# A change to a kernel

A Trainium2 kernel in raw Bass. Each change is traced through the code before it is run; then its result is given, and at the end why.

## The inputs

From the reference program:

~~~python
kernel_name = 'mk_cond_seq_d1_seqx_r2_d9c5c8'
~~~

The reference program's inputs, by name, type and shape:

~~~text
x: float32 [2, 2048, 512]
cond_1024: float32 [2, 512]
L0_cond_Wc: float32 [512, 3072]
L0_cond_bc: float32 [3072]
L0_cond_Wq: float32 [512, 512]
L0_cond_bq: float32 [512]
L0_cond_Wk: float32 [512, 512]
L0_cond_bk: float32 [512]
L0_cond_Wv: float32 [512, 512]
L0_cond_bv: float32 [512]
L0_cond_Wo: float32 [512, 512]
L0_cond_bo: float32 [512]
L0_cond_W1: float32 [512, 2048]
L0_cond_b1: float32 [2048]
L0_cond_W2: float32 [2048, 512]
L0_cond_b2: float32 [512]
~~~

## The kernel

This version passes the check below. Parts that the changes do not touch are left out, as marked.

~~~python
import concourse.bass as bass
from concourse import mybir
from contextlib import ExitStack
F32 = mybir.dt.float32
F32R = mybir.dt.float32r
ALU = mybir.AluOpType
ACT = mybir.ActivationFunctionType
AX = mybir.AxisListType
P = 128
B, S, H = 2, 2048, 512
NH = 16
DH = H // NH
# ... lines 13 to 15 left out
HPG = P // DH
G = NH // HPG
TOK = 512
TT = TOK // P
NBLK = B * S // TOK
BPB = S // TOK
# ... lines 22 to 25 left out
N_IT = B * G * BPB
# ... lines 27 to 29 left out
N_TILES = N_IT * NKT
N_BLOCKS = N_TILES // 2
N_QUADS = N_TILES // 4
# ... lines 33 to 41 stand in the diff
SCALE_MSA, SHIFT_MSA, SCALE_MLP, SHIFT_MLP = 0, KT, 2 * KT, 3 * KT
G_MSA, GBO, G_MLP, GB2 = range(4)
# ... lines 44 to 48 left out
class Shared:
    def __init__(self, nc, ctx):
        def sb(name, shape):
            return ctx.enter_context(nc.sbuf_tensor(name, shape, F32))
        self.ident = sb("ident", [P, P])
        self.ones = sb("ones", [P, P])
# ... lines 55 to 65 stand in the diff
    def __init__(self, nc, ctx):
        def sb(name, shape, dt=F32):
            return ctx.enter_context(nc.sbuf_tensor(name, shape, dt))
        self.space = [Space(nc, ctx, f"late{n}") for n in range(7)]
        self.wo = sb("wo", [P, KT, H])
# ... lines 71 to 78 stand in the diff
        self.y_normed, self.last_normed, self.y_stored = sem("y_normed"), sem("last_normed"), sem("y_stored")
        self.y_taken, self.d_taken, self.small_ready = sem("y_taken"), sem("d_taken"), sem("small_ready")
        self.inv_stored, self.inv_in = sem("inv_stored"), sem("inv_in")
class Feed:
    def __init__(self, nc, ctx, sh, late):
        def sb(name, shape, dt=F32):
            return ctx.enter_context(nc.sbuf_tensor(name, shape, dt))
        def sem(name):
            return ctx.enter_context(nc.semaphore(name))
        self.wo_raw, self.wo_hi, self.wo_lo = sh.space[1].plain, sh.space[2].parts, late.space[0].parts
        self.first_y, self.first_y_hi, self.first_y_lo = late.space[1].plain, late.space[3].parts, sh.space[0].parts
        self.xb = [sh.space[1].plain, late.space[2].plain]
        self.first_gated = self.xn = late.wo
# ... lines 92 to 102 stand in the diff
        self.norm_step, self.stats_seen, self.stats_ready = sem("norm_step2"), sem("stats_seen2"), sem("stats_ready2")
# ... lines 104 to 120 left out
def project(nc, sh, late, x, c, Wc, bc, Wq, bq, Wk, bk, Wv, bv, b1, bo, b2):
    with ExitStack() as ctx:
        def sb(name, shape, dt=F32):
            return ctx.enter_context(nc.sbuf_tensor(name, shape, dt))
        def pb(name, shape):
            return ctx.enter_context(nc.psum_tensor(name, shape, F32))
        def sem(name):
            return ctx.enter_context(nc.semaphore(name))
        rows = sb("rows", [ROWS, P])
        c_silu = sb("c_silu", [P, KT, P // KT])
# ... lines 131 to 136 stand in the diff
        wc = [t.plain for t in late.space[0:2]]
        bc_wide = late.space[2].plain
        xb = [t.plain for t in late.space[3:5]]
# ... lines 140 to 154 left out
        g_bank = pb("g_bank", [P, H])
        m_bank = [c_bank, g_bank]
# ... lines 157 to 159 left out
        wc_in = [sem(f"wc_in{n}") for n in range(6)]
# ... lines 161 to 167 stand in the diff
        w_hi_ready, wk_hi_ready, w_split = sem("w_hi_ready"), sem("wk_hi_ready"), [sem(f"w_split{n}") for n in range(3)]
# ... lines 169 to 198 left out
        def _(sp):
# ... lines 200 to 220 left out
            def store(k, i, q, load_next):
                for m in range(N_QK):
                    dst = (sh.q_parts, sh.k_parts)[m % 2]
                    group, tok = sp.snap(k // BPB * G + m // 2), sp.snap(k % BPB * TOK)
# ... lines 225 to 246 left out
            for k in range(NBLK - 1):
# ... lines 248 to 253 left out
                    load_km(k - BPB + 2)
# ... lines 255 to 263 stand in the diff
                sp.wait_ge(s, 1 + 16 * NBLK * TT // 2)
# ... lines 265 to 295 left out
        def _(v):
            steps = [0]
            def after(ins):
                steps[0] += 1
                ins.then_inc(dve, 1)
                v.wait_ge(dve, steps[0])
# ... lines 302 to 348 left out
            def mod_columns(e, column):
                v.wait_ge(g_done, RESULTS[e] + 1)
                part = PARTS[e]
                for b in range(B):
                    last = v.tensor_tensor(sh.mod[:, b, column:column + KT], g_bank[:, :].rearrange("p (t b) -> p b t", t=H // 2)[:, b, 0:KT],
                                           sh.vecs[:, ROW_BC + part * KT:ROW_BC + (part + 1) * KT], ALU.add)
                last.then_inc(g_taken, 1)
            def gate(e, b):
# ... lines 357 to 364 stand in the diff
                elif e == 3:
                    mod_columns(e, SCALE_MLP)
                else:
                    gate(e, b)
# ... lines 369 to 380 left out
            def early(n):
# ... lines 382 to 384 left out
                else:
                    i, j = EARLY[n]
                    c, hs = j // (HPG * TT), j % (HPG * TT)
# ... lines 388 to 553 left out
def maxima_at(i, s):
    return [(1 + g // N_MAX, g % N_MAX) for g in range(maxima_issued(i, s), maxima_issued(i, s + 1)) if 1 + g // N_MAX < N_IT]
def row_at(i, s):
# ... lines 557 to 565 stand in the diff
        uses = []
        for i in range(N_IT):
            for s in range(N_SC):
                uses += [("max", j, n) for j, n in maxima_at(i, s)]
                if row_at(i, s):
# ... lines 571 to 577 stand in the diff
        for at, use in enumerate(uses):
            reader = "scalar" if use[0] == "sum" else "vector"
            counts[reader] += 1
            self.bank[use], self.count[use] = at % self.BANKS, counts[reader]
# ... lines 582 to 588 stand in the diff
    with ExitStack() as ctx:
        def sb(name, shape, dt=F32):
            return ctx.enter_context(nc.sbuf_tensor(name, shape, dt))
        def pb(name, shape):
            return ctx.enter_context(nc.psum_tensor(name, shape, F32))
        def sem(name):
            return ctx.enter_context(nc.semaphore(name))
        keys = [t.parts for t in key_spaces(sh, late)] + [sb("keys7", [STACK + 1, HPG, TOK], F32R)]
# ... lines 597 to 608 stand in the diff
        ring = MaxRing()
        last_banks = [m_bank[n] for n in ring.last_banks()]
# ... lines 611 to 614 left out
# ... lines 615 to 633 stand in the diff
        def quad_done(c):
            return quad_folded[c % 2], 16 * (c // 2 + 1)
        block = ctx.enter_context(nc.Block())
        @block.sync
        def _(sp):
# ... lines 639 to 654 left out
            def iteration(i):
                group, qt = i // BPB, i % BPB
# ... lines 657 to 664 left out
                if i == N_IT - BPB:
                    sp.dma_start(feed.wo_raw[:, :, :], Wo.rearrange("(t p) n -> p t n", p=P)).then_inc(feed.wo_in, 16)
                    for g in range(G):
                        sp.dma_start(feed.first_y[:, g, :], sh.y_cols[g, :, 0:TOK]).then_inc(feed.y_in[g], 16)
# ... lines 669 to 672 left out
                if qt == BPB - 1 and more_groups:
                    next_v(i, 2)
# ... lines 675 to 680 stand in the diff
            sp.dma_start(feed.xb[0][:, :, :], x[0, 0:TOK, :].rearrange("(t p) d -> p t d", p=P)).then_inc(feed.x_in[0], 16)
            sp.wait_ge(feed.y_split, G)
            sp.dma_start(feed.w1_first[:, :, :], W1[:, 0:MLP // 4].rearrange("(t p) n -> p t n", p=P)).then_inc(feed.w1_in[0], 16)
            sp.wait_ge(s_done, N_SC * (N_IT - 1) + N_SC // BPB)
            sp.dma_start(feed.w2_first[:, :, :], W2[0:MLP // 4, :].rearrange("(j p) n -> p j n", p=P)).then_inc(feed.w2_in[0], 16)
        @block.gpsimd
        def _(pool):
# ... lines 688 to 696 left out
# ... lines 697 to 704 stand in the diff
                pool.wait_ge(p_done, HPG * (4 * c + 1) + hs.stop)
# ... lines 706 to 720 stand in the diff
                pool.wait_ge(first_ready, 2 * c + 2)
                pool.wait_ge(second_ready, 2 * c + 2)
                accumulate(first_home(c)[:, :, :], second_home(c)[:, :, :]).then_inc(quad_folded[c % 2], 16)
            def fold_half(h):
                pool.wait_ge(*quad_done(2 * h))
# ... lines 726 to 733 stand in the diff
# ... lines 734 to 737 left out
            WO_LO_AT = (LAST_QUAD - 6, LAST_QUAD - 5, LAST_QUAD - 4, LAST_QUAD - 3)
# ... lines 739 to 748 stand in the diff
                    first_pair(c, PAIR[0])
                if c % 2 == 1 and 3 <= c <= LAST_QUAD + 1:
                    fold_half((c - 3) // 2)
                if 1 <= c <= LAST_QUAD:
# ... lines 753 to 760 stand in the diff
                if c == LAST_QUAD + 2:
# ... lines 762 to 792 stand in the diff
                    act.wait_ge(inv_in, 16 * i)
                act.dma_start(sh.inv_rows, inv_small[:, :]).then_inc(inv_stored, 16)
            def load_inv(i):
                act.wait_ge(inv_stored, 16 * (i + 1))
                if i:
                    act.wait_ge(y_normed, i)
                act.dma_start(inv[:, :], sh.inv_rows.rearrange("h (a n) -> h a n", a=1).broadcast_to([HPG, DH, TOK])).then_inc(inv_in, 16)
# ... lines 800 to 806 stand in the diff
            def bias_first_y(g):
                act.wait_ge(feed.y_in[g], 16)
                act.activation(feed.first_y_hi[:, g, :], feed.first_y[:, g, :], ACT.Identity, bias=sh.vecs[:, ROW_BV + g:ROW_BV + g + 1])
                act.activation(feed.first_y[:, g, :], feed.first_y[:, g, :], ACT.Identity, bias=sh.vecs[:, ROW_BV + g:ROW_BV + g + 1]).then_inc(feed.y_biased, 1)
            def modulate_first(t):
                act.wait_ge(feed.t_done, t + 1)
                act.wait_ge(feed.xm_split, t + 1)
                act.activation(feed.xm[:, t, :], last_banks[t % 2][:, :], ACT.Identity, scale=sh.mod[:, 0, SCALE_MLP + t:SCALE_MLP + t + 1],
                               bias=sh.mod[:, 0, SHIFT_MLP + t:SHIFT_MLP + t + 1]).then_inc(feed.t_taken, 1)
            SPARE = (3, 7, 9, 11)
            def slot_free(tile):
                c, r = tile // 4, tile % 4
                act.wait_ge(av_done, tile + 1)
                if r == 0:
                    act.wait_ge(*firsts(c))
                if r == 2:
                    act.wait_ge(second_ready, 2 * c + 2)
# ... lines 824 to 847 stand in the diff
                        bias_first_y(SPARE.index(t))
                    if i == N_IT - 1 and t in (12, 14):
                        modulate_first(t - 12)
                        modulate_first(t - 11)
            take_y(N_IT - 1)
            take_last_sums()
        @block.vector
        def _(v):
            def maximum(i, n):
                c, hs = n // (HPG * TT), n % (HPG * TT)
                v.wait_ge(m_done, ring.count["max", i, n])
                v.tensor_reduce(part_max[:, i % 2, hs, c:c + 1], m_bank[ring.bank["max", i, n]][:, :], AX.X, ALU.max).then_inc(m_taken, 1)
            def negative(i):
                v.wait_ge(m_taken, ring.count["max", i, N_MAX - 1])
                v.tensor_reduce(neg_max[:, :], part_max[:, i % 2, :, :], AX.X, ALU.max, negate=True).then_inc(neg_ready, 1)
            def as_row(i):
                v.wait_ge(m_done, ring.count["row", i])
                if i:
                    v.wait_ge(row_in[(i - 1) % 2], 16 * ((i - 1) // 2 + 1))
# ... lines 867 to 887 stand in the diff
                v.wait_ge(feed.x1_step, t + 1)
                v.bn_stats(feed.stats[:, t, :], feed.xb[0][:, t, :]).then_inc(feed.norm_step, 1)
# ... lines 890 to 902 left out
            def first_w1_hi(j):
                v.wait_ge(feed.w1_in[0], 16)
                v.wait_ge(s_done, N_SC * (N_IT - 1) + 2 * N_SC // BPB)
                v.tensor_copy(feed.w1_hi(j), feed.w1_first[:, :, j * P:(j + 1) * P]).then_inc(feed.w1_hi_ready, 1)
            def first_split(t):
# ... lines 908 to 910 left out
# ... lines 911 to 920 stand in the diff
                                    probs[:, (4 * c + 1) % RING, hs, :], ALU.add).then_inc(last_first_ready, 1)
            for i in range(N_IT - 1):
                for s in range(N_SC):
                    for j, n in maxima_at(i, s):
                        maximum(j, n)
                        if n == N_MAX - 1:
# ... lines 927 to 935 stand in the diff
# ... lines 936 to 939 left out
# ... lines 940 to 945 stand in the diff
            first_split(0)
            first_split(1)
# ... lines 948 to 954 stand in the diff
                after = ring.free_after[use]
                if after is not None:
                    pe.wait_ge({"vector": m_taken, "scalar": d_taken}[after[0]], after[1])
# ... lines 958 to 981 left out
            def times_v(tile):
# ... lines 983 to 985 left out
                if t == 0 and i:
                    pe.wait_ge(y_taken, i)
                pe.wait_ge(p_done, HPG * (tile + 1))
                for h in range(HPG):
                    last = pe.matmul(y_bank[h * DH:(h + 1) * DH, :], vs[:, t, h * DH:(h + 1) * DH], probs[:, tile % RING, h, :],
# ... lines 991 to 1015 stand in the diff
                t, r = divmod(n, 3 * G)
# ... lines 1017 to 1027 stand in the diff
                y, w = ((feed.first_y_hi, feed.wo_hi), (feed.first_y_hi, feed.wo_lo), (feed.first_y_lo, feed.wo_hi))[part]
                last = pe.matmul(last_banks[(0, 2, 3, 1)[t]][:, :], y[:, g, s], w[:, g, :], start=r == 0, stop=r == 3 * G - 1)
# ... lines 1030 to 1047 left out
            for i in range(N_IT):
                pe.wait_ge(row_in[i % 2], 16 * (i // 2 + 1))
                for t in range(NKT):
                    for h in range(HPG):
# ... lines 1052 to 1057 left out
                        if i == N_IT - 1 and 0 <= n < 3 * G * TT:
                            first_out(n)
                            first_out(n + 1)
                    if i == N_IT - 1 and t in (11, 13):
                        first_transposes(t - 11)
# ... lines 1063 to 1077 stand in the diff
            return ctx.enter_context(nc.sbuf_tensor(name, shape, dt))
        def pb(name, shape):
            return ctx.enter_context(nc.psum_tensor(name, shape, F32))
        def sem(name):
            return ctx.enter_context(nc.semaphore(name))
# ... lines 1083 to 1087 left out
        xb, xn, xm, xm_hi, xm_lo = feed.xb, feed.xn, feed.xm, feed.xm_hi, feed.xm_lo
        stats, mv, var_eps, rstd, neg_half = feed.stats, feed.mv, feed.var_eps, feed.rstd, feed.neg_half
# ... lines 1090 to 1095 stand in the diff
        wo_bank = [o_bank, t_bank]
        w1_in, w2_in, y_in, x_in = feed.w1_in, feed.w2_in, feed.y_in, feed.x_in
        stored = [sem(f"stored{q}") for q in range(2)]
        y_biased, y_split, x_biased, wo_done, wo_taken, x1_step = feed.y_biased, feed.y_split, feed.x_biased, feed.wo_done, feed.wo_taken, feed.x1_step
# ... lines 1100 to 1105 left out
        x_blocks = x.rearrange("b (n t p) d -> (b n) p t d", t=TT, p=P)
# ... lines 1107 to 1113 stand in the diff
                group, tok = k // BPB * G, k % BPB * TOK
                sp.wait_ge(late.y_stored, 16 * (BPB * (group + G - 1) + k % BPB + 1))
                for g in range(G):
                    sp.dma_start(yb[:, g, :], sh.y_cols[group + g, :, tok:tok + TOK]).then_inc(y_in[g], 16)
            def load_w1(c):
                sp.dma_start(w1_raw[c][:, :, :], W1[:, c * MLP // 4:(c + 1) * MLP // 4].rearrange("(t p) n -> p t n", p=P)).then_inc(w1_in[c], 16)
# ... lines 1120 to 1132 stand in the diff
                load_w1(c)
                load_w2(c)
            def body(k, i, q, load_next):
                if load_next:
# ... lines 1137 to 1142 stand in the diff
                    sp.wait_ge(late.last_normed, 1)
                    store_y(N_IT - 1)
                for t in range(TT):
                    sp.wait_ge(out_ready, TT * k + t + 1)
                    sp.dma_start(out_blocks[k, t], xb[q][:, t, :]).then_inc(stored[q], 16)
# ... lines 1148 to 1158 left out
        def _(pool):
            for s, n in ((h_split, 2), (down_done, 2), (acc_taken, 4)):
# ... lines 1161 to 1167 stand in the diff
                pool.tensor_tensor(xb[q][:, t, :], xb[q][:, t, :], gate(b, GBO), ALU.add).then_inc(x_biased, 1)
            def root(k):
                pool.wait_ge(stats_ready, k + 1)
# ... lines 1171 to 1176 stand in the diff
                pool.wait_ge(w1_hi_ready, n + 1)
# ... lines 1178 to 1182 left out
            def body(k, i, q, b, has_next):
                for j in range(MT):
                    n = MT * k + j
                    if has_next or j < MT - 2:
# ... lines 1187 to 1196 stand in the diff
                        if j == 8:
                            root(k + 1)
                        if 9 <= j < 9 + TT:
                            bias_x1(k + 1, 1 - q, b, j - 9)
# ... lines 1201 to 1207 left out
        def _(v):
# ... lines 1209 to 1213 left out
            def residual(k, q, b, t):
                n = TT * k + t
                bank = wo_bank[t % 2]
# ... lines 1217 to 1231 left out
            def normalise(k, q):
                v.wait_ge(rstd_ready, k + 1)
                for t in range(TT):
                    last = v.tensor_scalar(xn[:, t, :], xb[q][:, t, :], mv[:, t, 0:1], rstd[:, t:t + 1], ALU.subtract, ALU.mult)
                last.then_inc(xn_ready, 1)
# ... lines 1237 to 1248 left out
            def split_h(n, j):
                v.wait_ge(up_taken, 2 + n + 1)
                v.wait_ge(down_done, n + 1)
                v.tensor_copy(h_hi[:, j % 2, :], h[:, j % 2, :]).then_inc(h_hi_step, 1)
# ... lines 1253 to 1258 stand in the diff
            def result(k, q):
                v.wait_ge(x1_biased, TT * (k + 1))
                v.wait_ge(acc_taken, 4 + TT * (k + 1))
                for t in range(TT):
                    v.tensor_tensor(xb[q][:, t, :], xb[q][:, t, :], gated[:, t, :], ALU.add).then_inc(out_ready, 1)
# ... lines 1264 to 1270 left out
            def body(k, q, b, next_b, has_next):
# ... lines 1272 to 1298 left out
# ... lines 1299 to 1309 stand in the diff
# ... lines 1310 to 1318 left out
        def _(act):
# ... lines 1320 to 1325 left out
            def modulate(k, b, t):
                act.wait_ge(t_done, KT * k + t + 1)
                act.wait_ge(xm_split, KT * k + t + 1)
                act.activation(xm[:, t, :], t_bank[:, :], ACT.Identity,
                               scale=sh.mod[:, bass.ds(b, 1), SCALE_MLP + t].rearrange("p a -> p (a)"),
                               bias=sh.mod[:, bass.ds(b, 1), SHIFT_MLP + t].rearrange("p a -> p (a)")).then_inc(t_taken, 1)
# ... lines 1332 to 1415 left out
        sh = Shared(nc, ctx)
        late = Late(nc, ctx)
        project(nc, sh, late, x, cond, Wc, bc, Wq, bq, Wk, bk, Wv, bv, b1, bo, b2)
        feed = Feed(nc, ctx, sh, late)
# ... lines 1420 to 1436 left out
~~~

## The check

Each version is built for the chip and then run in the instruction-level simulator with its race detector on. The run must end, and the outputs must be finite and agree with the reference within bounds. A version can fail by a data race, a semaphore race, a deadlock, NaN or inf, wrong values, a read of memory that it has not written, or a refusal by the build. The simulator fills memory that was never written with NaN and refuses most reads of bytes that still belong to an earlier tile.

## Change 1, to the kernel above

~~~diff
--- before.py
+++ after.py
@@ -33,9 +33,8 @@
 QPI = NKT // 4
 LAST_QUAD = N_QUADS - QPI
 RING = 5
-HALF_QUADS = 2
-LAST_HALF = LAST_QUAD // HALF_QUADS
-HPI = QPI // HALF_QUADS
+LAST = N_IT - 1
+HALVES = 4
 EARLY_LEAD, LEAD, BEFORE = 12, 20, 3
 ROW_BC, ROW_BQ, ROW_BK, ROW_BV, ROW_B1, ROW_C = 0, 6 * KT, 7 * KT, 8 * KT, 9 * KT, 9 * KT + MT
 ROWS = ROW_C + B * KT
@@ -55,11 +54,11 @@
         self.vecs = sb("vecs", [P, ROWS])
         self.bq_scaled = sb("bq_scaled", [P, KT])
         self.mod = sb("mod", [P, B, 4 * KT])
-        self.gates = sb("gates", [P, B, 4, H])
         self.space = [Space(nc, ctx, f"space{n}") for n in range(3)]
         self.q_parts = nc.dram_tensor("q_parts", [B * G, P, 2, S], F32, kind="Internal").ap()
         self.k_parts = nc.dram_tensor("k_parts", [B * G, P, 2, S], F32, kind="Internal").ap()
         self.v_rows = nc.dram_tensor("v_rows", [B * S, H], F32, kind="Internal").ap()
+        self.gate_rows = nc.dram_tensor("gate_rows", [P, B * 4, H], F32, kind="Internal").ap()
         self.inv_rows = nc.dram_tensor("inv_rows", [HPG, TOK], F32, kind="Internal").ap()
         self.y_cols = nc.dram_tensor("y_cols", [B * G, P, S], F32, kind="Internal").ap()
 class Late:
@@ -71,8 +70,8 @@
         self.part_max = sb("part_max", [P, 2, HPG * TT, BPB])
         self.neg_max = sb("neg_max", [P, HPG * TT])
         self.neg_max_row = sb("neg_max_row", [HPG * TT, P], F32R)
-        self.y_buf, self.d_raw, self.inv = sb("y_buf", [P, 2, TOK]), sb("d_raw", [P, HPI, TOK]), sb("inv", [P, TOK])
-        self.d_small, self.d_total = sb("d_small", [P, HPI, HPG * TOK // P]), sb("d_total", [P, HPG * TOK // P])
+        self.y_buf, self.d_raw, self.inv = sb("y_buf", [P, 3, TOK]), sb("d_raw", [P, 2, TOK]), sb("inv", [P, TOK])
+        self.d_small = sb("d_small", [P, HPG * TOK // P])
         self.inv_small = sb("inv_small", [P, HPG * TOK // P])
         def sem(name):
             return ctx.enter_context(nc.semaphore(name))
@@ -92,11 +91,13 @@
         self.xm, self.xm_hi, self.xm_lo = late.space[6].plain, late.space[3].parts, sh.space[0].parts
         self.w1_first, self.w2_first = late.space[1].plain, late.space[4].plain
         self.w1_parts = late.space[5].parts
+        self.first_gates = sb("first_gates", [P, 2, H])
         self.stats, self.mv = sb("stats2", [P, TT, 6]), sb("mv2", [P, TT, 2])
         self.var_eps, self.rstd, self.neg_half = sb("var_eps2", [P, TT]), sb("rstd2", [P, TT]), sb("neg_half2", [P, TT])
         self.bank = [ctx.enter_context(nc.psum_tensor(f"shared_bank{n}", [P, TOK], F32)) for n in range(MaxRing.BANKS)]
         self.w1_in, self.w2_in = [sem(f"w1_in{c}") for c in range(4)], [sem(f"w2_in{c}") for c in range(4)]
         self.y_in, self.x_in = [sem(f"y_in{g}") for g in range(G)], [sem(f"x2_in{q}") for q in range(2)]
+        self.gates_in = sem("gates_in")
         self.wo_in, self.wo_hi_ready, self.wo_split, self.half_ready = sem("wo_in"), sem("wo_hi_ready"), sem("wo_split"), sem("half_ready")
         self.y_biased, self.y_split = sem("y_biased"), sem("y_split")
         self.x_biased, self.wo_done, self.wo_taken, self.x1_step = sem("x_biased"), sem("wo_done"), sem("wo_taken"), sem("x1_step")
@@ -131,6 +132,7 @@
         select = sb("select", [P, B])
         select_wide = sb("select_wide", [P, B, P])
         c_part = sb("c_part", [P, 2, H])
+        gates = sb("gates", [P, B * 4, H])
         w_raw = [t.plain[:, :, :] for t in sh.space]
         w_hi = sb("w_hi", [P, 3, KT, H], F32R)
         w_lo = sb("w_lo", [P, 3, KT, H], F32R)
@@ -161,7 +163,7 @@
         x_in = [sem(f"x_in{n}") for n in range(2)]
         const_ready, rows_t, vecs_ready = sem("const_ready"), sem("rows_t"), sem("vecs_ready")
         km_early, qm_early = [sem(f"km_early{c}") for c in range(BPB)], [sem(f"qm_early{u}") for u in range(2)]
-        next_in, ones_early = sem("next_in"), sem("ones_early")
+        next_in, ones_early, gates_stored = sem("next_in"), sem("ones_early"), sem("gates_stored")
         em_done, em_taken, early_neg = sem("em_done"), sem("em_taken"), sem("early_neg")
         silu_ready, select_ready = sem("silu_ready"), sem("select_ready")
         c_done, c_taken, g_done, g_taken = sem("c_done"), sem("c_taken"), sem("g_done"), sem("g_taken")
@@ -255,9 +257,11 @@
                 if k == NBLK - 2:
                     sp.wait_ge(g_taken, LAST_RESULT)
                     load_early(qm[1], sh.q_parts, Q_PARTS, 1, qm_early[1])
+                    sp.dma_start(sh.gate_rows, gates[:, :, :]).then_inc(gates_stored, 16)
             store(NBLK - 1, NBLK // 2 - 1, 1, False)
             sp.wait_ge(next_in, 16)
             sp.wait_ge(ones_early, BPB)
+            sp.wait_ge(gates_stored, 16)
             for s in qk_stored:
                 sp.wait_ge(s, 1 + 16 * NBLK * N_QK // 4)
             for s in v_stored:
@@ -357,8 +361,8 @@
                 wide, gate, bias = ((0, G_MSA, GBO), (1, G_MLP, GB2))[e - 4]
                 v.wait_ge(wide_in, 16 * 4)
                 v.wait_ge(g_done, RESULTS[e] + b + 1)
-                after(v.tensor_tensor(sh.gates[:, b, gate, :], g_bank[:, :], bc_wide[:, wide, :], ALU.add))
-                v.tensor_tensor(sh.gates[:, b, bias, :], sh.gates[:, b, gate, :], bc_wide[:, 2 + wide, :], ALU.mult).then_inc(g_taken, 1)
+                after(v.tensor_tensor(gates[:, 4 * b + gate, :], g_bank[:, :], bc_wide[:, wide, :], ALU.add))
+                v.tensor_tensor(gates[:, 4 * b + bias, :], gates[:, 4 * b + gate, :], bc_wide[:, 2 + wide, :], ALU.mult).then_inc(g_taken, 1)
             def result(e, b):
                 if e == 2:
                     mod_columns(e, SHIFT_MLP)
@@ -557,9 +561,9 @@
     return i + 1 < N_IT and maxima_issued(i, s) <= N_MAX * (i + 1) + BEFORE - 1 < maxima_issued(i, s + 1)
 def due_sums(b):
     if b >= N_BLOCKS - 3:
-        first = LAST_HALF + b - (N_BLOCKS - 3)
-        return (first - 1, first) if first == LAST_HALF else (first,)
-    return ((b - 9) // 4,) if b >= 9 and b % 4 == 1 else ()
+        first = LAST + b - (N_BLOCKS - 3)
+        return (first - 1, first) if first == LAST else (first,)
+    return ((b - 16) // 8,) if b >= 16 and b % 8 == 0 else ()
 class MaxRing:
     BANKS = 4
     def __init__(self):
@@ -571,7 +575,7 @@
                     uses.append(("row", i + 1))
                 b, within = divmod(N_SC * i + s, 2 * HPG)
                 if within == 2 * HPG - 1:
-                    uses += [("sum", u) for u in due_sums(b) if u <= LAST_HALF]
+                    uses += [("sum", u) for u in due_sums(b) if u <= LAST]
         self.bank, self.count, self.free_after = {}, {}, {}
         counts = {"vector": 0, "scalar": 0}
         after = []
@@ -582,7 +586,7 @@
             after.append((reader, counts[reader]))
             self.free_after[use] = after[at - self.BANKS] if at >= self.BANKS else None
     def last_banks(self):
-        held = [self.bank["sum", LAST_HALF + n] for n in (-2, -1, 0)]
+        held = [self.bank["sum", LAST + n] for n in (-2, -1, 0)]
         unused, = set(range(self.BANKS)) - set(held)
         return [unused, *held]
 def attend(nc, sh, late, feed, x, Wo, W1, W2):
@@ -597,12 +601,12 @@
         queries = [t.parts for t in query_spaces(sh, late)]
         vs = sb("vs", [P, NKT, P])
         probs = sb("probs", [P, RING, HPG, TOK])
-        half_sum = [sb(f"half_sum{n}", [P, HPG, TOK]) for n in range(3)]
+        half_sum = [sb(f"half_sum{n}", [P, HPG, TOK]) for n in range(HALVES)]
         first_sum = [sb(f"first_sum{n}", [P, HPG, TOK]) for n in range(2)]
         second_sum = [sb("second_sum0", [P, HPG, TOK]), late.wo]
         part_max, neg_max, neg_max_row = late.part_max, late.neg_max, late.neg_max_row
         y_buf, d_raw, inv = late.y_buf, late.d_raw, late.inv
-        d_small, d_total, inv_small = late.d_small, late.d_total, late.inv_small
+        d_small, inv_small = late.d_small, late.inv_small
         s_bank = [pb(f"s_bank{n}", [P, TOK]) for n in range(3)]
         y_bank = pb("y_bank", [P, TOK])
         m_bank = feed.bank
@@ -615,19 +619,18 @@
         ones_row = sem("ones_row")
         s_done, p_done, av_done, d_done = sem("s_done"), sem("p_done"), sem("av_done"), sem("d_done")
         first_ready, second_ready, last_first_ready = sem("first_ready"), sem("second_ready"), sem("last_first_ready")
-        quad_folded, half_folded = [sem(f"quad_folded{n}") for n in range(2)], sem("half_folded")
+        last_third_ready = sem("last_third_ready")
+        quad_folded, half_folded, whole_folded = [sem(f"quad_folded{n}") for n in range(2)], sem("half_folded"), sem("whole_folded")
         y_taken, d_taken, y_normed, small_ready = late.y_taken, late.d_taken, late.y_normed, late.small_ready
-        d_moved, d_summed = sem("d_moved"), sem("d_summed")
+        d_moved = sem("d_moved")
         inv_stored, inv_in, y_stored = late.inv_stored, late.inv_in, late.y_stored
         m_done, m_taken, neg_ready = sem("m_done"), sem("m_taken"), sem("neg_ready")
         PAIR = (slice(0, HPG // 2), slice(HPG // 2, HPG))
         def first_home(c):
             if c >= LAST_QUAD:
-                return (half_sum[2], first_sum[0], first_sum[1], half_sum[2])[c - LAST_QUAD]
-            return half_sum[c // 2 % 3] if c % 2 == 0 else first_sum[c // 2 % 2]
+                return (half_sum[3], half_sum[2], first_sum[0], second_sum[0])[c - LAST_QUAD]
+            return half_sum[c // 2 % HALVES] if c % 2 == 0 else first_sum[c // 2 % 2]
         def second_home(c):
-            if c >= LAST_QUAD:
-                return (second_sum[0], half_sum[0], second_sum[0], half_sum[1])[c - LAST_QUAD]
             return second_sum[c % 2]
         def firsts(c):
             return (first_ready, 2 * c + 2) if c < LAST_QUAD else (last_first_ready, 2 * (c - LAST_QUAD) + 2)
@@ -675,6 +678,7 @@
                     next_v(i, 3)
             for c in range(BPB):
                 load_v(0, c)
+            sp.dma_start(feed.first_gates[:, :, :], sh.gate_rows[:, 0:2, :]).then_inc(feed.gates_in, 16)
             for i in range(N_IT - 1):
                 iteration(i)
             sp.wait_ge(feed.wo_split, KT)
@@ -697,8 +701,12 @@
             pool.wait_ge(feed.half_ready, 1)
             def first_free(c):
                 h = c // 2
-                if c % 2 == 0 and h >= 3:
-                    pool.wait_ge(d_done, h - 2)
+                if c % 2 == 0 and h >= HALVES:
+                    old = h - HALVES
+                    if old % 2 == 0:
+                        pool.wait_ge(d_done, old // 2 + 1)
+                    else:
+                        pool.wait_ge(whole_folded, 16 * (old // 2 + 1))
                 if c % 2 == 1 and h >= 2:
                     pool.wait_ge(half_folded, 16 * (h - 1))
             def first_pair(c, hs):
@@ -706,15 +714,22 @@
                 pool.tensor_tensor(first_home(c)[:, hs, :], probs[:, 4 * c % RING, hs, :],
                                    probs[:, (4 * c + 1) % RING, hs, :], ALU.add).then_inc(first_ready, 1)
             def second_pair(c):
-                if c < LAST_QUAD + 1:
-                    if c >= 2:
-                        pool.wait_ge(*quad_done(c - 2))
-                else:
-                    pool.wait_ge(d_done, LAST_HALF + (-1, 1, 0)[c - LAST_QUAD - 1])
+                if c >= 2:
+                    pool.wait_ge(*quad_done(c - 2))
                 for hs in PAIR:
                     pool.wait_ge(p_done, HPG * (4 * c + 3) + hs.stop)
                     pool.tensor_tensor(second_home(c)[:, hs, :], probs[:, (4 * c + 2) % RING, hs, :],
                                        probs[:, (4 * c + 3) % RING, hs, :], ALU.add).then_inc(second_ready, 1)
+            def last_adds(c):
+                home, q = first_home(c), c - LAST_QUAD
+                for n, hs in enumerate(PAIR):
+                    pool.wait_ge(last_first_ready, 2 * q + n + 1)
+                    pool.wait_ge(p_done, HPG * (4 * c + 2) + hs.stop)
+                    pool.tensor_tensor(home[:, hs, :], home[:, hs, :], probs[:, (4 * c + 2) % RING, hs, :], ALU.add).then_inc(last_third_ready, 1)
+                for n, hs in enumerate(PAIR):
+                    pool.wait_ge(last_third_ready, 2 * q + n + 1)
+                    pool.wait_ge(p_done, HPG * (4 * c + 3) + hs.stop)
+                    pool.tensor_tensor(home[:, hs, :], home[:, hs, :], probs[:, (4 * c + 3) % RING, hs, :], ALU.add).then_inc(second_ready, 1)
             def accumulate(onto, what):
                 return pool.dma_start(onto.rearrange("p h n -> p (h n)"), what.rearrange("p h n -> p (h n)"), accum_op=ALU.add)
             def fold_quad(c):
@@ -726,8 +741,9 @@
                 pool.wait_ge(*quad_done(2 * h + 1))
                 accumulate(first_home(2 * h)[:, :, :], first_home(2 * h + 1)[:, :, :]).then_inc(half_folded, 16)
             def first_bias(t):
+                pool.wait_ge(feed.gates_in, 16)
                 pool.wait_ge(feed.x_in[0], 16)
-                pool.tensor_tensor(feed.xb[0][:, t, :], feed.xb[0][:, t, :], sh.gates[:, 0, GBO, :], ALU.add).then_inc(feed.x_biased, 1)
+                pool.tensor_tensor(feed.xb[0][:, t, :], feed.xb[0][:, t, :], feed.first_gates[:, GBO, :], ALU.add).then_inc(feed.x_biased, 1)
             def first_root():
                 pool.wait_ge(feed.stats_ready, 1)
                 pool.tensor_tensor(feed.rstd[:, :], feed.var_eps[:, :], feed.neg_half[:, :], ALU.pow).then_inc(feed.rstd_ready, 1)
@@ -739,10 +755,13 @@
             def wo_low(t):
                 pool.wait_ge(feed.wo_hi_ready, t + 1)
                 pool.tensor_tensor(feed.wo_lo[:, t, :], feed.wo_raw[:, t, :], feed.wo_hi[:, t, :].bitcast(F32), ALU.subtract).then_inc(feed.wo_split, 1)
+            def fold_whole(i):
+                pool.wait_ge(half_folded, 16 * (2 * i + 2))
+                accumulate(half_sum[2 * i % HALVES][:, :, :], half_sum[(2 * i + 1) % HALVES][:, :, :]).then_inc(whole_folded, 16)
             def normalise(i):
                 pool.wait_ge(y_taken, i + 1)
                 pool.wait_ge(inv_in, 16 * (i + 1))
-                pool.tensor_tensor(y_buf[:, i % 2, :], y_buf[:, i % 2, :], inv[:, :], ALU.mult).then_inc(y_normed, 1)
+                pool.tensor_tensor(y_buf[:, i % 3, :], y_buf[:, i % 3, :], inv[:, :], ALU.mult).then_inc(y_normed, 1)
             for c in range(N_QUADS):
                 if c < LAST_QUAD:
                     first_free(c)
@@ -753,8 +772,10 @@
                     fold_quad(c - 1)
                 if c < LAST_QUAD:
                     first_pair(c, PAIR[1])
-                if c % QPI == QPI - 2 and c // QPI >= 2:
-                    normalise(c // QPI - 2)
+                if c % QPI == QPI - 2 and 1 <= c // QPI < LAST:
+                    fold_whole(c // QPI - 1)
+                if c % QPI == QPI - 2 and c // QPI >= 3:
+                    normalise(c // QPI - 3)
                 if c == LAST_QUAD:
                     for t in range(TT):
                         first_bias(t)
@@ -762,31 +783,33 @@
                     first_root()
                     first_w1_lo(0)
                     first_w1_lo(1)
-                second_pair(c)
+                if c < LAST_QUAD:
+                    second_pair(c)
+                else:
+                    last_adds(c)
                 if c in WO_LO_AT:
                     wo_low(WO_LO_AT.index(c))
         @block.scalar
         def _(act):
             def take_y(i):
                 act.wait_ge(av_done, NKT * (i + 1))
-                if i >= 2:
-                    act.wait_ge(y_stored, 16 * (i - 1))
-                act.activation(y_buf[:, i % 2, :], y_bank[:, :], ACT.Copy).then_inc(y_taken, 1)
-            def take_sum(h):
-                act.wait_ge(d_done, h + 1)
-                if h >= HPI and h % HPI == 0:
-                    act.wait_ge(d_moved, 16 * h)
-                act.activation(d_raw[:, h % HPI, :], m_bank[ring.bank["sum", h]][:, :], ACT.Copy).then_inc(d_taken, 1)
+                if i >= 3:
+                    act.wait_ge(y_stored, 16 * (i - 2))
+                act.activation(y_buf[:, i % 3, :], y_bank[:, :], ACT.Copy).then_inc(y_taken, 1)
+            def take_sum(i):
+                act.wait_ge(d_done, i + 1)
+                if i:
+                    act.wait_ge(d_moved, 16 * i)
+                act.activation(d_raw[:, 0, :], m_bank[ring.bank["sum", i]][:, :], ACT.Copy).then_inc(d_taken, 1)
             def take_last_sums():
-                act.wait_ge(d_done, LAST_HALF + QPI)
-                act.wait_ge(d_moved, 16 * LAST_HALF)
-                act.activation(d_raw[:, 0, :], m_bank[ring.bank["sum", LAST_HALF]][:, :], ACT.Copy).then_inc(d_taken, 1)
+                act.wait_ge(d_done, LAST + QPI)
+                act.wait_ge(d_moved, 16 * LAST)
+                act.activation(d_raw[:, 0, :], m_bank[ring.bank["sum", LAST]][:, :], ACT.Copy).then_inc(d_taken, 1)
             def move_sums(i):
-                act.wait_ge(d_taken, HPI * (i + 1))
+                act.wait_ge(d_taken, i + 1)
                 if i:
                     act.wait_ge(small_ready, i)
-                for q in range(HPI):
-                    act.dma_start(d_small[:, q, :], d_raw[0:P:DH, q, :]).then_inc(d_moved, 16)
+                act.dma_start(d_small[:, :], d_raw[0:P:DH, 0, :]).then_inc(d_moved, 16)
             def store_inv(i):
                 act.wait_ge(small_ready, i + 1)
                 if i:
@@ -800,7 +823,7 @@
             def store_y(i):
                 group, tok = i // BPB, i % BPB * TOK
                 act.wait_ge(y_normed, i + 1)
-                act.dma_start(sh.y_cols[group, :, tok:tok + TOK], y_buf[:, i % 2, :]).then_inc(y_stored, 16)
+                act.dma_start(sh.y_cols[group, :, tok:tok + TOK], y_buf[:, i % 3, :]).then_inc(y_stored, 16)
             def wo_high(t):
                 act.wait_ge(feed.wo_in, 16)
                 act.activation(feed.wo_hi[:, t, :], feed.wo_raw[:, t, :], ACT.Copy).then_inc(feed.wo_hi_ready, 1)
@@ -824,24 +847,33 @@
             for i in range(N_IT):
                 for t in range(NKT):
                     tile = NKT * i + t
-                    if t == 2 and i:
+                    if t == 3 and i:
                         take_y(i - 1)
-                    if tile >= 20 and tile % 8 == 4 and (tile - 20) // 8 < LAST_HALF:
-                        take_sum((tile - 20) // 8)
+                    if t == 2 and i >= 2:
+                        take_sum(i - 2)
+                    if t == 12 and i == LAST:
+                        take_sum(LAST - 1)
                     for h in range(HPG):
                         act.wait_ge(s_done, HPG * tile + h + 1)
                         if h == 0 and tile >= RING:
                             slot_free(tile - RING)
                         act.activation(probs[:, tile % RING, h, :], s_bank[(HPG * tile + h) % 3][:, :], ACT.Exp).then_inc(p_done, 1)
-                    if i >= 2:
+                    if i >= 3:
                         if t == 1:
-                            store_inv(i - 2)
+                            store_inv(i - 3)
                         if t == 5:
-                            load_inv(i - 2)
+                            load_inv(i - 3)
                         if t == 13:
-                            store_y(i - 2)
-                    if i and t == 13:
-                        move_sums(i - 1)
+                            store_y(i - 3)
+                    if i >= 2 and t == 7:
+                        move_sums(i - 2)
+                    if i == LAST:
+                        if t == 11:
+                            store_inv(LAST - 2)
+                        if t == 13:
+                            move_sums(LAST - 1)
+                        if t == 15:
+                            load_inv(LAST - 2)
                     if i == N_IT - 3 and t in SPARE:
                         wo_high(SPARE.index(t))
                     if i == N_IT - 2 and t in SPARE:
@@ -867,21 +899,20 @@
                 v.tensor_copy(neg_max_row[:, :], m_bank[ring.bank["row", i]][0:HPG * TT, 0:P]).then_inc(m_taken, 1)
             INVERT_AT = 3
             def invert_small(i):
-                v.wait_ge(d_moved, 16 * HPI * (i + 1))
-                v.tensor_reduce(d_total[:, :], d_small[:, :, :].rearrange("p q a -> p a q"), AX.X, ALU.add).then_inc(d_summed, 1)
-                v.wait_ge(d_summed, i + 1)
+                v.wait_ge(d_moved, 16 * (i + 1))
                 if i:
                     v.wait_ge(inv_stored, 16 * i)
-                v.reciprocal(inv_small[:, :], d_total[:, :]).then_inc(small_ready, 1)
+                v.reciprocal(inv_small[:, :], d_small[:, :]).then_inc(small_ready, 1)
             def first_y_low(g):
                 v.wait_ge(s_done, N_SC * (N_IT - 1))
                 v.wait_ge(feed.y_biased, g + 1)
                 v.tensor_tensor(feed.first_y_lo[:, g, :], feed.first_y[:, g, :], feed.first_y_hi[:, g, :].bitcast(F32),
                                 ALU.subtract).then_inc(feed.y_split, 1)
             def first_residual(t):
+                v.wait_ge(feed.gates_in, 16)
                 v.wait_ge(*quad_done(LAST_QUAD - 1))
                 v.wait_ge(feed.wo_done, 1 + t + 1)
-                v.tensor_tensor(feed.first_gated[:, t, :], last_banks[(0, 2, 3, 1)[t]][:, :], sh.gates[:, 0, G_MSA, :], ALU.mult).then_inc(feed.wo_taken, 1)
+                v.tensor_tensor(feed.first_gated[:, t, :], last_banks[(0, 2, 3, 1)[t]][:, :], feed.first_gates[:, G_MSA, :], ALU.mult).then_inc(feed.wo_taken, 1)
                 v.wait_ge(feed.wo_taken, 1 + t + 1)
                 v.wait_ge(feed.x_biased, t + 1)
                 v.tensor_tensor(feed.xb[0][:, t, :], feed.xb[0][:, t, :], feed.first_gated[:, t, :], ALU.add).then_inc(feed.x1_step, 1)
@@ -911,10 +942,14 @@
                 v.tensor_tensor(feed.xm_lo[:, t, :], feed.xm[:, t, :], feed.xm_hi[:, t, :].bitcast(F32), ALU.subtract).then_inc(feed.xm_split, 1)
             def last_first(q):
                 c = LAST_QUAD + q
-                if q % 3 == 0:
-                    v.wait_ge(d_done, LAST_HALF - 2 + q)
+                if q == 0:
+                    v.wait_ge(whole_folded, 16 * (LAST - 1))
+                elif q == 1:
+                    v.wait_ge(d_done, LAST - 1)
+                elif q == 2:
+                    v.wait_ge(half_folded, 16 * (LAST_QUAD // 2 - 1))
                 else:
-                    v.wait_ge(half_folded, 16 * (LAST_HALF - 2 + q))
+                    v.wait_ge(*quad_done(LAST_QUAD - 2))
                 for hs in PAIR:
                     v.wait_ge(p_done, HPG * (4 * c + 1) + hs.stop)
                     v.tensor_tensor(first_home(c)[:, hs, :], probs[:, 4 * c % RING, hs, :],
@@ -927,9 +962,9 @@
                             negative(j)
                     if row_at(i, s):
                         as_row(i + 1)
-                    if s == INVERT_AT and i >= 2:
-                        invert_small(i - 2)
-            invert_small(N_IT - 3)
+                    if s == INVERT_AT and i >= 3:
+                        invert_small(i - 3)
+            invert_small(LAST - 3)
             for g in range(G):
                 first_y_low(g)
             last_first(0)
@@ -940,6 +975,7 @@
             first_residual(3)
             first_variance()
             first_normalise()
+            invert_small(LAST - 2)
             last_first(2)
             first_w1_hi(0)
             first_w1_hi(1)
@@ -948,7 +984,7 @@
             last_first(3)
             first_split(2)
             first_split(3)
-            invert_small(N_IT - 2)
+            invert_small(LAST - 1)
         @block.tensor
         def _(pe):
             def bank_free(use):
@@ -991,25 +1027,27 @@
                                      start=(t == 0), stop=(t == NKT - 1))
                 last.then_inc(av_done, 1)
             def add_up(u, h, part, start, stop):
-                bank = m_bank[ring.bank["sum", min(u, LAST_HALF)]]
+                bank = m_bank[ring.bank["sum", min(u, LAST)]]
                 return pe.matmul(bank[h * DH:(h + 1) * DH, :], sh.ones[:, 0:DH], part, start=start, stop=stop)
             def sums(u):
-                if u <= LAST_HALF:
+                if u <= LAST:
                     bank_free(("sum", u))
-                if u in (LAST_HALF - 1, LAST_HALF):
-                    pe.wait_ge(feed.wo_taken, 1 + 2 + u - (LAST_HALF - 1))
-                if u < LAST_HALF:
-                    pe.wait_ge(half_folded, 16 * (u + 1))
+                if u in (LAST - 1, LAST):
+                    pe.wait_ge(feed.wo_taken, 1 + 2 + u - (LAST - 1))
+                if u < LAST - 1:
+                    pe.wait_ge(whole_folded, 16 * (u + 1))
                     for h in range(HPG):
-                        last = add_up(u, h, first_home(2 * u)[:, h, :], True, True)
+                        last = add_up(u, h, half_sum[2 * u % HALVES][:, h, :], True, True)
+                elif u == LAST - 1:
+                    pe.wait_ge(half_folded, 16 * (2 * u + 2))
+                    for h in range(HPG):
+                        add_up(u, h, half_sum[2 * u % HALVES][:, h, :], True, False)
+                        last = add_up(u, h, half_sum[(2 * u + 1) % HALVES][:, h, :], False, True)
                 else:
-                    c = LAST_QUAD + u - LAST_HALF
-                    pe.wait_ge(*firsts(c))
-                    for h in range(HPG):
-                        add_up(u, h, first_home(c)[:, h, :], c == LAST_QUAD, False)
+                    c = LAST_QUAD + u - LAST
                     pe.wait_ge(second_ready, 2 * c + 2)
                     for h in range(HPG):
-                        last = add_up(u, h, second_home(c)[:, h, :], False, c == N_QUADS - 1)
+                        last = add_up(u, h, first_home(c)[:, h, :], c == LAST_QUAD, c == N_QUADS - 1)
                 last.then_inc(d_done, 1)
             OUT_FROM = 6
             def first_out(n):
@@ -1017,11 +1055,9 @@
                 g, part = divmod(r, 3)
                 if n == 0:
                     pe.wait_ge(feed.wo_split, KT)
-                    pe.wait_ge(d_taken, LAST_HALF - 2)
-                if r == 0 and t in (1, 2):
                     pe.wait_ge(m_taken, ring.count["row", N_IT - 1])
                 if r == 0 and t == 3:
-                    pe.wait_ge(d_taken, LAST_HALF - 1)
+                    pe.wait_ge(d_taken, LAST - 1)
                 if t == 0 and part == 0:
                     pe.wait_ge(feed.y_split, g + 1)
                 s = slice(t * P, (t + 1) * P)
@@ -1063,15 +1099,19 @@
                         first_transposes(t - 10)
                     if t % 2 == 1:
                         b = (NKT * i + t) // 2
+                        if b % 8 == 0:
+                            for u in due_sums(b):
+                                sums(u)
                         if b:
                             times_v(2 * b - 2)
                             times_v(2 * b - 1)
-                        for u in due_sums(b):
-                            sums(u)
+                        if b % 8:
+                            for u in due_sums(b):
+                                sums(u)
             first_up()
             times_v(N_TILES - 2)
             times_v(N_TILES - 1)
-            sums(LAST_HALF + QPI - 1)
+            sums(LAST + QPI - 1)
 def feed_forward(nc, sh, late, feed, x, W1, W2, out):
     with ExitStack() as ctx:
         def sb(name, shape, dt=F32):
@@ -1090,6 +1130,8 @@
         h = sb("h", [P, 2, TOK])
         h_hi, h_lo = sb("h_hi", [P, 2, TOK], F32R), sb("h_lo", [P, 2, TOK], F32R)
         gated = sb("gated", [P, TT, TOK])
+        gates = sb("gates2", [P, B * 4 - 2, H])
+        gates_in = sem("gates2_in")
         acc_bank = [pb(f"acc_bank{t}", [P, H]) for t in range(TT)]
         first_up, second_up, t_bank, o_bank = [feed.bank[n] for n in MaxRing().last_banks()]
         up_bank = [first_up, second_up]
@@ -1107,7 +1149,7 @@
         out_blocks = out.rearrange("b (n t p) d -> (b n) t p d", t=TT, p=P)
         block = ctx.enter_context(nc.Block())
         def gate(b, which):
-            return sh.gates[:, bass.ds(b, 1), which, :].rearrange("p a n -> p (a n)")
+            return feed.first_gates[:, which, :] if 4 * b + which < 2 else gates[:, 4 * b + which - 2, :]
         @block.sync
         def _(sp):
             def load_y(k):
@@ -1120,13 +1162,15 @@
             def load_w2(c):
                 sp.dma_start(w2_raw[c][:, :, :], W2[c * MLP // 4:(c + 1) * MLP // 4, :].rearrange("(j p) n -> p j n", p=P)).then_inc(w2_in[c], 16)
             def store_y(i):
-                sp.dma_start(sh.y_cols[i // BPB, :, i % BPB * TOK:(i % BPB + 1) * TOK], late.y_buf[:, i % 2, :]).then_inc(late.y_stored, 16)
+                sp.dma_start(sh.y_cols[i // BPB, :, i % BPB * TOK:(i % BPB + 1) * TOK], late.y_buf[:, i % 3, :]).then_inc(late.y_stored, 16)
             load_y(1)
             sp.dma_start(xb[1][:, :, :], x_blocks[1]).then_inc(x_in[1], 16)
             sp.wait_ge(late.small_ready, N_IT - 1)
             sp.dma_start(sh.inv_rows, late.inv_small[:, :]).then_inc(late.inv_stored, 16)
             load_w1(1)
             load_w2(1)
+            sp.dma_start(gates[:, :, :], sh.gate_rows[:, 2:4 * B, :]).then_inc(gates_in, 16)
+            sp.wait_ge(late.y_normed, N_IT - 2)
             sp.wait_ge(late.inv_stored, 16 * (N_IT - 1))
             sp.dma_start(late.inv[:, :], sh.inv_rows.rearrange("h (a n) -> h a n", a=1).broadcast_to([HPG, DH, TOK])).then_inc(late.inv_in, 16)
             for c in (2, 3):
@@ -1137,6 +1181,8 @@
                     sp.wait_ge(y_split, KT * (k + 2))
                     load_y(k + 2)
                 if k == 0:
+                    store_y(N_IT - 3)
+                    sp.wait_ge(late.y_stored, 16 * (N_IT - 2))
                     sp.wait_ge(late.y_normed, N_IT - 1)
                     store_y(N_IT - 2)
                     sp.wait_ge(late.y_stored, 16 * (N_IT - 1))
@@ -1161,7 +1207,7 @@
                 pool.sem_inc(s, n)
             def normalise_y(i):
                 pool.wait_ge(late.inv_in, 16 * (i + 1))
-                pool.tensor_tensor(late.y_buf[:, i % 2, :], late.y_buf[:, i % 2, :], late.inv[:, :], ALU.mult).then_inc(late.y_normed, 1)
+                pool.tensor_tensor(late.y_buf[:, i % 3, :], late.y_buf[:, i % 3, :], late.inv[:, :], ALU.mult).then_inc(late.y_normed, 1)
             def bias_x(i, q, b, t):
                 if t == 0:
                     pool.wait_ge(x_in[q], 16 * (i + 1))
@@ -1171,6 +1217,7 @@
                 pool.tensor_tensor(rstd[:, :], var_eps[:, :], neg_half[:, :], ALU.pow).then_inc(rstd_ready, 1)
             def bias_x1(k, q, b, t):
                 if t == 0:
+                    pool.wait_ge(gates_in, 16)
                     pool.wait_ge(xn_ready, k + 1)
                 pool.tensor_tensor(xb[q][:, t, :], xb[q][:, t, :], gate(b, GB2), ALU.add).then_inc(x1_biased, 1)
             def split_w1(n, j):
@@ -1187,10 +1234,12 @@
                         split_w1(n + 2, (j + 2) % MT)
                     if has_next or j < MT - 1:
                         split_w2(n + 1, (j + 1) % MT)
-                    if k == 0 and 1 <= j < 1 + TT:
-                        bias_x1(0, 0, 0, j - 1)
-                    if k == 0 and j == 1 + TT:
+                    if k == 0 and j == 0:
+                        normalise_y(N_IT - 3)
+                    if k == 0 and j == 4:
                         normalise_y(N_IT - 2)
+                    if k == 0 and 5 <= j < 5 + TT:
+                        bias_x1(0, 0, 0, j - 5)
                     if has_next:
                         if 2 <= j < 2 + TT:
                             bias_x(i, 1 - q, b, j - 2)
@@ -1253,6 +1302,7 @@
                 v.wait_ge(h_hi_step, n + 1)
                 v.tensor_tensor(h_lo[:, j % 2, :], h[:, j % 2, :], h_hi[:, j % 2, :].bitcast(F32), ALU.subtract).then_inc(h_split, 1)
             def result_gated(k, b):
+                v.wait_ge(gates_in, 16)
                 v.wait_ge(down_done, 2 + MT * (k + 1))
                 for t in range(TT):
                     v.tensor_tensor(gated[:, t, :], acc_bank[t][:, :], gate(b, G_MLP), ALU.mult).then_inc(acc_taken, 1)
@@ -1299,11 +1349,11 @@
                 result(k, q)
             QUARTER = TOK // 4
             def invert_last(n):
-                v.wait_ge(late.d_taken, LAST_HALF + 1)
+                v.wait_ge(late.d_taken, LAST + 1)
                 s = slice(n * QUARTER, (n + 1) * QUARTER)
                 v.reciprocal(late.d_raw[:, 1, s], late.d_raw[:, 0, s]).then_inc(inv_ready, 1)
             def normalise_last():
-                u = (N_IT - 1) % 2
+                u = (N_IT - 1) % 3
                 v.wait_ge(late.y_taken, N_IT)
                 v.wait_ge(inv_ready, 4)
                 v.tensor_tensor(late.y_buf[:, u, :], late.y_buf[:, u, :], late.d_raw[:, 1, :], ALU.mult).then_inc(late.last_normed, 1)
~~~

### Trace

1. The hunks in order.
 - Constants: `HALF_QUADS`, `LAST_HALF`, `HPI` become `LAST = 31`, `HALVES = 4`.
 - `sh.gates` leaves SBUF for DRAM `gate_rows`, with `gates` in `project`, `first_gates` in `Feed` and `gates2` in `feed_forward`.
 - `y_buf` grows to 3 slots; `d_small` loses an axis; `d_total` goes.
 - `due_sums` and `MaxRing` now have one sum per iteration.
 - `half_sum` has 4 buffers; semaphores `last_third_ready` and `whole_folded` are new.
 - Pool gains `last_adds` and `fold_whole`, and `normalise` lags by 3.
 - Act, vector and PE schedules move: inverses lag by 3, with extra calls in the last iteration.
 - `feed_forward` normalises and stores iterations 29 and 30, and reloads `inv` once.

2. Numbers: NKT=16, HPG=4, BPB=4, N_IT=32, N_QUADS=128, QPI=4, LAST_QUAD=124. Space per partition: `sh.gates` gives back 16 KiB everywhere. `project` takes 16 KiB back plus 2 KiB for `y_buf`. `attend` adds 8+2+4 KiB, a net of about -2. `feed_forward` adds 12+4+2, a net of about +2. The total cannot be formed; the growth is small.

3. Who writes the gates before each read? Rows 0 to 7 are written by the vector engine. The store follows `sp.wait_ge(g_taken, LAST_RESULT)`, and `sp.wait_ge(gates_stored, 16)` precedes the loads. Rows 0 and 1 land under `feed.gates_in`, which both `first_bias` and `first_residual` wait on. Rows 2 to 7 land under `gates2_in`, waited on by `bias_x1` on pool and `result_gated` on vector. At k=0 the early `bias_x` uses b=0, row 1, hence `first_gates`. Uses of b=1 come after those waits in program order. Closed.

4. `half_sum` slots. For h>=4, `first_free` waits on the reader of h-4. An even one is the target that `sums` reads (`d_done` old//2+1); an odd one is the source of `fold_whole` (`whole_folded`). h=4 waits `d_done`>=1; h=5 waits `whole_folded`>=16. `fold_whole(0)` is issued at c=6, and h=5 starts at c=10. At the end h=60 and 61 sit in slots 0 and 1, and `sums(30)` reads both after `half_folded`>=992, which is 62 folds. Closed.

5. Last quads. c=124 uses slot 3, freed by `whole_folded`>=480 (fold 29, source 59%4=3). c=125 uses slot 2, freed by `d_done`>=30 (`sums(29)`, 58%4=2). c=126 uses `first_sum[0]`, last read by fold 60, `half_folded`>=976. c=127 uses `second_sum[0]`, last read for c=122, `quad_done(122)`. `last_adds` waits `last_first_ready` and then `last_third_ready` for each half, so its in-place chain is ordered. A ring slot for r==2 waits `second_ready`, which follows both adds. Closed.

6. Could the last iteration deadlock? `sums(29)` is due at b=248, t=1, and `take_sum(29)` follows at t=2, so `d_taken`=30 is there for `first_out` at t==3. Act at t=11 calls `store_inv(29)`, needing `small_ready`>=30 from `invert_small(29)`. That needs `d_moved`>=480 (`move_sums(29)` at t=7) and vector's `first_normalise`. The latter needs output projections that PE issues with the scores of t<=11, and `first_root` at c=126, behind `last_adds(125)`, which needs tile 503 (t=7). None needs an exp after t=11. At PE t=11, `sums(30)` and `sums(31)` need `wo_taken`>=3 and 4 and `second_ready`>=250, all reachable. `take_sum(30)` at t=12 follows. No cycle appears.

7. Sums path. `take_sum(i)` writes `d_raw[:, 0, :]` after `d_moved`>=16*i, so the previous move has read it. `take_last_sums` waits 16*31. `move_sums(i)` waits `small_ready`>=i before it overwrites `d_small`. Ring and PE agree in order, the sum at a b with b%8==0 being issued once that block's scores are out. Closed.

8. `y_buf` slots mod 3. `take_y(i)` waits `y_stored`>=16*(i-2), which means the store of i-3 has landed. For i=31 that is store 28, issued at i=31, t=13, before `take_y(31)`. Slots for 29, 30, 31 are 2, 0, 1. Normalisations 0 to 28 run in `attend`, 29 and 30 in `feed_forward`, 31 in `normalise_last`. Closed.

9. Now `sh.inv_rows`, one DRAM buffer reused each iteration. Within `attend`, `store_inv(i)` guards the overwrite with `act.wait_ge(inv_in, 16 * i)`, so load i-1 has finished reading it. The last load there is now `load_inv(LAST - 2)`, iteration 29, at i=31, t=15: it waits `inv_stored`>=480 and `y_normed`>=29, then starts a DMA reading `inv_rows` that raises `inv_in` to 480.
 The next write is in `feed_forward`: `sp.wait_ge(late.small_ready, N_IT - 1)` and then `sp.dma_start(sh.inv_rows, late.inv_small[:, :])`. Does anything make `inv_in`>=480 precede it?

10. Candidates, one at a time. `small_ready`=31 comes from `invert_small(30)`, which waits `d_moved`>=496 and `inv_stored`>=480; both can be met before load 29 even starts. Act after t=15 runs `take_y(31)` and `take_last_sums`, waiting on `av_done`, `y_stored`, `d_done` and `d_moved`, never `inv_in`. Pool's last `normalise` in `attend` is 28, which waits `inv_in`>=464. The first wait for 480 is `normalise_y(29)` on pool in `feed_forward`, concurrent with sync. The new `sp.wait_ge(late.y_normed, N_IT - 2)` would imply it, but stands after the store, guarding the write of `late.inv`. `load_y(1)` waits only `y_stored`.

11. Did the version before have this order? There, `normalise(29)` ran on pool at c=126 and waited `inv_in`>=480 before the block ended, so the read was complete before sync went on. The lag of 3 moves that wait into the next block.

12. Does the end of a Block supply it? It can order engines' instructions; the DMA here, once issued by the scalar engine, goes on by itself. `project` explicitly waits for its stores at the end of its block, consistent with that. The Trainium skill's DMA page says that placement on a queue or engine does not order DMAs and that the completion semaphore does. The two DMAs here are even issued from different engines. How the left-out builder ends a Block is not printed, which leaves some doubt.

13. The remaining tail is sound: the load of iteration 30 into `late.inv` waits `y_normed`>=30 and `inv_stored`>=496, and `store_y(29)` follows the same wait.

14. Weighing: gates, folds, banks and the last-iteration waits close. One fault stands: the `inv_rows` store of iteration 30 is not ordered after the DMA read of iteration 29. In time the read would often finish first, so values may be right, but a detector of unordered accesses should report a race on that DRAM buffer.

Verdict before the run: it fails with a data race (chance of passing: 20 in 100).

### Result

The version failed with a data race.

~~~text
RaceCondition: Single-core race (core 0)
WRITE(inv_rows) without proper synchronization with prior op READ(inv_rows) that updates inv_in to 480, but this WRITE only waited on inv_in >= 464. Both are SDMA packets (numbered per (queue, engine) ring, over the whole run, in the order their producers registered them): prior is packets on HWDGE queue of Activation (qActDynamicHW) engines 0,1,2,3 (#119 on engine 0); current is packets on HWDGE queue of SP (qSPDynamicHW) engines 0,1,2,3,4,5,6,7,8,9,10,11,12,13,14,15 (#394 on engine 0): different DMA queues, and nothing but a waited semaphore orders packets across queues. Remedy: wait the ear [cut]
Prior Instruction I-11183 : ACT DMACopy wait:S[y_normed]>=29 out=[dt.float32@inv_set:[[512, 128], [1, 1], [1, 512]]] in=[dt.float32@inv_rows_set:[[512, 4], [0, 32], [1, 512]]] queue=qActDynamicHW mode=Copy oob_is_err=True cce_op=AluOpType.bypass single_packet=False ant_dge_precooked=False  update:S[inv_in]+=16
Current Instruction I-26853 :  SP DMACopy wait:S[small_ready]>=31 out=[dt.float32@inv_rows_set:[[16, 128], [1, 16]]] in=[dt.float32@inv_small_set:[[16, 128], [1, 16]]] queue=qSPDynamicHW mode=Copy oob_is_err=True cce_op=AluOpType.bypass single_packet=False ant_dge_precooked=True  update:S[inv_stored]+=16
~~~

## Trying a fix

Steps 9 and 10 found this. The prior read is `load_inv(LAST - 2)`, which brings `inv_in` to 480; the current write is sync's `inv_rows` store after `small_ready`>=31. Its chain reaches only 464, from the last pool `normalise` in `attend`, iteration 28.

~~~diff
--- before.py
+++ after.py
@@ -1167,4 +1167,5 @@
             sp.dma_start(xb[1][:, :, :], x_blocks[1]).then_inc(x_in[1], 16)
             sp.wait_ge(late.small_ready, N_IT - 1)
+            sp.wait_ge(late.inv_in, 16 * (N_IT - 2))
             sp.dma_start(sh.inv_rows, late.inv_small[:, :]).then_inc(late.inv_stored, 16)
             load_w1(1)
~~~

`16 * (N_IT - 2)` is 480, so the store starts after all packets of the iteration 29 read have landed. That load depends on `inv_stored`>=480 and `y_normed`>=29, neither of which needs the waiting sync engine, and the increment to 496 comes from a later DMA of sync itself. No space is added. The remaining risk is a second fault in the rest of `feed_forward`, which this stop may have hidden. Chance of passing: 84 in 100.

The patched version passed the check.

The run confirms that the added wait removes the reported race, and no second fault showed; the patched version was not run on a chip. The patch cures the fault: sync waits for 480 before it overwrites `inv_rows`, and the whole change stays. It gives up only an early start of that store and of the `load_w1(1)`, `load_w2(1)` and gate loads queued behind it.

## Why change 1 failed

The rule is the one on the Trainium skill's DMA page: a DMA that touches bytes of an earlier one on another queue is ordered after it by a wait on the earlier one's completion semaphore, its own or one that it follows through other semaphores, and not by placement on a queue or engine.

Before the change, `store_y(29)` on the scalar engine at t=13 waited `y_normed`>=30 just before `move_sums(30)`, so `small_ready` at 31 implied the finished read.

On a chip. By the DMA page a chip is exposed too: the read could pick up iteration 30's inverses for iteration 29. Whether its timing would do so was not run.

The trace in hindsight. The forecast was right. Steps 9 and 10 decided it: they named the read, the write and the missing wait. Step 11 correctly found the lost protection: at c=126 the pool now normalises 28 where it normalised 29. It credited the end of the block and did not name the path through the semaphores: at t=13 `store_y(29)` stood before `move_sums(30)`, where the new code has `store_y(28)`, which needs only `y_normed`>=29.

Step 12's doubt is settled: the end of the block did not order the read before the write. Step 6 leaned on left-out lines for where the output projections are issued, and step 3 on left-out lines of the vector body. The patched version, which differs by one wait, passed, so no second fault showed in the simulator. Step 14's remark that the read would often finish first was not run.

To carry over. When a change delays a pipeline stage so that its last trips fall into a later block, list the waits which the moved consumers made. For each reused buffer, check that the next DMA write is still ordered after a wait on the last DMA read's completion semaphore, directly or through other semaphores.
